# A change to a kernel

A Trainium2 kernel in raw Bass. Each change is traced through the code before it is run; then its result is given, and at the end why.

## The inputs

The reference program's inputs, by name, type and shape:

~~~text
x: float32 [3125, 256]
src: int32 [50000]
dst: int32 [50000]
L0_gnn_W: float32 [256, 256]
L0_gnn_att_src: float32 [4, 64]
L0_gnn_att_dst: float32 [4, 64]
L0_gnn_bias: float32 [256]
L0_mix_Wqkv: float32 [768, 256]
L0_mix_bqkv: float32 [768]
L0_mix_Wproj: float32 [256, 256]
L0_mix_bproj: float32 [256]
L0_mix_temperature: float32 [1, 8, 1, 1]
L0_ffn_Wg: float32 [8, 256]
L0_ffn_bg: float32 [8]
L0_ffn_W1: float32 [8, 1024, 256]
L0_ffn_b1: float32 [8, 1024]
L0_ffn_W2: float32 [8, 256, 1024]
L0_ffn_b2: float32 [8, 256]
~~~

## The kernel

This version passes the check below. Parts that the changes do not touch are left out, as marked.

~~~python
from contextlib import ExitStack, contextmanager
import concourse.bass as bass
from concourse import mybir
F32 = mybir.dt.float32
I32 = mybir.dt.int32
U32 = mybir.dt.uint32
BF16 = mybir.dt.bfloat16
U8 = mybir.dt.uint8
ALU = mybir.AluOpType
ACT = mybir.ActivationFunctionType
X = mybir.AxisListType.X
ds = bass.ds
P = 128
# ... lines 14 to 16 left out
GH, GD = 4, 64
MH, MD = 8, 32
NE, HID = 8, 1024
NT = -(-N // P)
TAIL = N - (NT - 1) * P
NP = NT * P
KD = D // P
HC = HID // P
AH = 2 * GH
# ... lines 26 to 32 left out
EP = 392
EPAD = EP * P
GE = 256
NG = EPAD // GE
NS = NG + NT - 1
TE = GE // P
NSP = 2 * P
SB = 2
# ... lines 41 to 48 stand in the diff
BIG = 1e30
TOPK = 2
JB = 4
# ... lines 52 to 59 left out
        self.eng, self.sem, self.n, self.i, self.per, self.k = eng, sem, 0, None, 0, 0
# ... lines 61 to 81 left out
        for part, lag in parts:
# ... lines 83 to 99 left out
def gps_layer(nc, x, src, dst, wcat, wgt, att_src, att_dst, gbias, bqkv, wpt, bproj, temp,
# ... lines 101 to 104 left out
    def sem(name):
        return ctx.enter_context(nc.semaphore(name))
    def dram(name, shape, dt=F32):
        return nc.dram_tensor(name, shape, dt, kind="Internal").ap()
    def ap(t, off, pairs):
        return bass.AP(t.tensor, t.offset + off, pairs)
    def rows(t, n, w, off=0):
        return ap(t, off, [[0, n], [1, w]])
    with ctx:
# ... lines 114 to 117 left out
        assert LC * LW == NT
        h_d = dram("h_d", [NP, D])
# ... lines 120 to 126 stand in the diff
        scr_d = dram("scr_d", [NG, GE * GH])
        dl_d = dram("dl_d", [NSP, GE], BF16)
        xn_d = dram("xn_d", [NP + P, D])
# ... lines 130 to 134 left out
        identf = sb("identf", [P, P])
# ... lines 136 to 139 left out
        iota_p = sb("iota_p", [P, 1])
        nas = sb("nas", [P, NT, AH])
        small = sb("small", [P, 612])
        A = arena[:, :]
        G = arena[:, AW:AW + GW]
        C = acc[:, :]
        S = small[:, :]
        def view(base, off, words, pat=None, **kw):
            v = base[:, off:off + words]
            return v.rearrange(pat, **kw) if pat else v
        AP0 = KD * NP
        W0 = AP0 + 11008
        RG0 = W0 + 2304
        OH0 = RG0 + NBUF * SB * TE * ACOL
        WM0 = OH0 + OB * SB * TE * P
        DL0 = WM0 + NS * TE * AH
# ... lines 156 to 186 left out
        ftc = [view(A, AP0 + g * 512, 512) for g in range(KD)]
        lcb = view(A, AP0 + 1024, 4 * P)
# ... lines 189 to 210 left out
        gb = [view(A, RG0 + u * SB * TE * ACOL, SB * TE * ACOL, "p (k c) -> p k c", c=ACOL) for u in range(NBUF)]
        oh = [view(A, OH0 + u * SB * TE * P, SB * TE * P, "p (k v) -> p k v", v=P) for u in range(OB)]
# ... lines 213 to 220 stand in the diff
        W2 = NE * KD * HID
        WEND = W2 + NE * HC * D
        W1P = 4
        assert KD * NP % W1P == 0 and (RG0 - KD * NP) % W1P == 0 and (WEND - RG0) % W1P == 0
# ... lines 225 to 234 left out
        FOFF = RG0
        FP = 2 * GH
        FM = 2 * JB
        NQ = P // JB
        EF = 328
        EI = EP - EF
        NM = EF * FP
        NHI = 112
        LB = 4
        lob = [view(A, AP0 + u * NM // 2, NM // 2).bitcast(BF16) for u in range(LB)]
        hib = [view(A, AP0 + LB * NM // 2 + u * NM // 4, NM // 4).bitcast(U8) for u in range(LB)]
        mskd = [view(A, FOFF + u * EF, EF) for u in range(FM)]
# ... lines 247 to 261 left out
        lo_b = view(A, o + 2 * EP, EP // 2).bitcast(BF16)
        hi_b = view(A, o + 2 * EP + 200, EP // 4).bitcast(U8)
        o += 2 * EP + 300
        fst = [view(A, o + u * EF, EF) for u in range(2)]
        o += 2 * EF
# ... lines 267 to 273 left out
        assert o <= RG0 + (NBUF - 2) * SB * TE * ACOL and LB * (NM // 2 + NM // 4) <= 9408
        QO = AP0 + 9408
# ... lines 276 to 283 left out
        sco = view(A, WM0, EP * GH, "p (h e) -> p h e", h=GH)
        scot = view(A, WM0 + EP * GH, EP * GH, "p (e h) -> p e h", h=GH)
        pn = [sb(f"pn{c}", [P, MD]) for c in range(NQC)]
        pn16 = sb("pn16", [P, MD])
# ... lines 288 to 296 stand in the diff
        fsrc = view(C, 5336, 2 * GE, "p (u w) -> p u w", u=2)
        fdl = view(C, 5848, 2 * GE, "p (u w) -> p u w", u=2)
        fdlb = view(C, 4312, GE).bitcast(BF16).rearrange("p (u w) -> p u w", u=2)
        sl_max = view(C, 0, 2 * GE * (GH + 1), "p (u w c) -> p u w c", u=2, c=GH + 1)
        sl_sco = view(C, 2744, 2 * GE * GH, "p (u w c) -> p u w c", u=2, c=GH)
        FL = 4800
        flag = view(C, FL, NS * TE)
        tables = sb("tables", [P, 2 * NS * TE])[:, :]
        dsc_i = view(tables, 0, EP).bitcast(I32)
        dsc = view(tables, EP, EP)
        tsrc = view(tables, 0, NS * TE).bitcast(I32)
        tdl = view(tables, NS * TE, NS * TE)
        dslot = view(A, RG0 + (NBUF - 2) * SB * TE * ACOL, NS * 12 // 2).bitcast(BF16).rearrange("p (q h s) -> p q h s", h=GH, q=3)
        adT = view(A, AP0 + 9472, GH * P)
        tselT = view(A, AP0 + 9984, 2 * P)
        tsel = view(A, AP0 + 10240, 2 * NT, "p (u t) -> p u t", u=2)
        dres = view(A, AP0 + 10292, 2 * NS, "p (h s) -> p h s", h=2)
        ts_row = sb("ts_row", [1, NSP], I32)
        ej_row = ts_row[:, 0:P]
        ps = ctx.enter_context(nc.psum_tensor("ps", [P, 8, 512], F32))
        psf = ps[:, :, :].rearrange("p b w -> p (b w)")
        SLOT_AT = (0, 9, 17)
        CHAIN = 24
        LOCAL = 40
# ... lines 321 to 333 stand in the diff
        def edges(step):
# ... lines 335 to 342 stand in the diff
            n = max(0, 2 * (r - KD) + slot)
            return min(n, NT)
# ... lines 345 to 364 left out
        s_hst = sem("h_rows_stored")
# ... lines 366 to 368 left out
        s_nrm = sem("norms")
        s_prep = sem("score_fetch_inputs")
        s_lod = sem("source_parts_stored")
        s_lol = [sem(f"source_parts_loaded{u}") for u in range(LB)]
# ... lines 373 to 376 left out
        s_fe = sem("score_rows_in_sbuf")
        s_scd = sem("score_rows_stored")
        s_scl = sem("edge_scores_loaded")
# ... lines 380 to 413 left out
        s_slt = sem("slot_rows_transposed")
# ... lines 415 to 422 stand in the diff
        s_dv = sem("destination_scores_read")
        s_wl = sem("log_weights")
# ... lines 425 to 475 left out
        s_slw = sem("slot_values_placed")
        s_dpu = sem("local_onehots_used")
# ... lines 478 to 510 left out
        has, mlog, slog, mtop, den, f1, f2 = (tail(NH, "p (t h) -> p t h", h=GH) for _ in range(7))
# ... lines 512 to 578 left out
        def _(sp):
# ... lines 580 to 584 left out
            full = E // EP
            def load_edges(t, v, done):
                for a, b in ((0, full - full % 16), (full - full % 16, full)):
                    sp.dma_start(v[a:b, :], t[a * EP:b * EP].rearrange("(p e) -> p e", e=EP)).then_inc(done, 16)
                sp.dma_start(v[full:full + 1, 0:E - full * EP],
                             t[full * EP:E].rearrange("(a e) -> a e", a=1)).then_inc(done, 16)
            sp.wait_ge(s_epad, 1)
# ... lines 592 to 611 stand in the diff
            sp.dma_start(dst_d.rearrange("g w -> (g w)").rearrange("(p e) -> p e", e=EP), dsc_i).then_inc(s_edst, 16)
            def load_parts(m):
                u = m % LB
                if m >= LB:
# ... lines 616 to 622 stand in the diff
            sp.dma_start(bqk_s, rows(bqkv, P, 2 * D)).then_inc(s_w, 16)
            sp.dma_start(bv_s, rows(bqkv, P, D, 2 * D)).then_inc(s_w, 16)
            sp.dma_start(tempb, rows(temp, P, MH)).then_inc(s_w, 16)
            for t in range(NT):
                sp.wait_ge(s_hrow, t + 1)
                sp.dma_start(h_d[t * P:(t + 1) * P, :], hrow[t][:, 0:D]).then_inc(s_hst, 16)
            for m in range(LB, NQ // 2):
# ... lines 630 to 634 left out
                if m % 4 == 2 and m > 2:
                    store_scores(m // 4 - 1)
                if m == 7:
                    sp.wait_ge(s_hst, 16 * NT)
# ... lines 639 to 656 stand in the diff
            sp.dma_start(wpt_s, wpt).then_inc(s_wpt, 16)
            sp.dma_start(bgb, rows(bg, P, NE)).then_inc(s_gw, 16)
            sp.dma_start(wg_s, wg).then_inc(s_gw, 16)
            sp.dma_start(b1_s[:, :], b1).then_inc(s_w2, 16)
            sp.wait_ge(s_hst, 16 * NT)
# ... lines 662 to 674 left out
            load_weights(KD * NP, RG0, W1P)
            sp.wait_ge(s_accd, NS)
            load_weights(RG0, WEND, W1P)
# ... lines 678 to 695 left out
        def _(pool):
# ... lines 697 to 726 left out
            def gather_scores(a, z):
                for g in range(a, z):
                    pool.indirect_dma_start(gat[:, g, :], None, asr_d,
                                            bass.IndirectOffsetOnAxis(gi[:, g:g + 1], 0)).then_inc(s_ga, 16)
# ... lines 731 to 735 left out
            for u in range(2):
                idx = bass.IndirectOffsetOnAxis(gs_i[:, u:u + 1], 0)
                pool.indirect_dma_start(sl_src[:, u, :], None, src_d, idx).then_inc(s_slg, 16)
# ... lines 739 to 745 stand in the diff
                if b >= NBUF:
                    pool.wait_ge(s_agg, SB * (b - NBUF + 1))
                for k in range(SB * TE):
                    j = b * SB * TE + k
                    pool.indirect_dma_start(gb[u][:, k, 0:D], None, h_d,
                                            bass.IndirectOffsetOnAxis(tsrc[:, j:j + 1], 0)).then_inc(s_gg[u], 16)
            pool.wait_ge(s_sh, 1)
            pool.wait_ge(s_mxd, 16)
            for u in range(2):
                idx = bass.IndirectOffsetOnAxis(gs_i[:, u:u + 1], 0)
# ... lines 756 to 758 left out
            for u in range(2):
                idx = bass.IndirectOffsetOnAxis(gs_i[:, u:u + 1], 0)
                pool.indirect_dma_start(sl_max[:, u].rearrange("p w c -> p (w c)"), None, max_d, idx).then_inc(s_slg, 16)
            pool.wait_ge(s_dpu, NL)
# ... lines 763 to 778 left out
            def load_tokens(j):
                if j >= XF:
                    pool.wait_ge(s_ft, j - XF + 1)
                pool.indirect_dma_start(xf[j % XF], None, xn_d,
                                        bass.IndirectOffsetOnAxis(pidx[:, j:j + 1], 0)).then_inc(s_fx[j % XF], 16)
# ... lines 784 to 799 left out
        def _(act):
# ... lines 801 to 844 left out
                A_.activation(below[t % CB], dsc, ACT.Sign, bias=edge0[:, t:t + 1], scale=-1.0, accum_out=cnt[:, t:t + 1])\
                  .then_inc(s_below, 1)
# ... lines 847 to 865 stand in the diff
                    act.wait_ge(s_agg, SB * (b - NBUF + 1))
                m = b * SB * TE
                A_.copy(gb[u][:, :, D:ACOL], wm[:, m:m + SB * TE, :])
            def scaled_messages(b):
# ... lines 870 to 872 left out
                for k in range(0 if b < early else KA, SB * TE):
# ... lines 874 to 881 left out
            def squares(t):
                u = t % 2
                act.wait_ge(s_prv, t + 1)
                if t:
                    act.wait_ge(s_ss, t)
                A_.activation(qksq, qk[u], ACT.Square).then_inc(s_sq, 1)
            def norms(t):
                u = t % 2
                act.wait_ge(s_ss, t + 1)
                if t >= 2:
                    act.wait_ge(s_qn, t - 1)
                A_.activation(rn[u], ssq[u], ACT.Sqrt).then_inc(s_nrm, 1)
            def wrap(t):
                u = t % XE
                act.wait_ge(s_qn, t + 1)
                A_.copy(ext[u][:, :, 2 * MD + 1:EW], ext[u][:, :, MD + 1:MD + 1 + SQ]).then_inc(s_kx, 1)
            def windows(t):
                act.wait_ge(s_kx, t + 1)
                if t:
                    act.wait_ge(s_phi, KD * t)
                else:
                    act.wait_ge(s_dv, NL // 2)
                A_.copy(kwin, ext[t % XE][:, :, MD + 1:EW]).then_inc(s_kp, 1)
# ... lines 905 to 911 left out
            def q_out(t):
                act.wait_ge(s_qt, t + 1)
                A_.copy(qT[:, :, t * P:(t + 1) * P], ps[:, 4, D:2 * D].rearrange("p (g n) -> p g n", g=KD)).then_inc(s_qtc, 1)
# ... lines 915 to 921 stand in the diff
                    A_.copy(w[:, k % 2, o:o + GH, :], v).then_inc(s_slw, 1)
# ... lines 923 to 933 stand in the diff
                slot_words(p, u, k)
# ... lines 935 to 940 stand in the diff
            act.wait_ge(s_slg, 16 * 8)
            A_.copy(C[:, 0:FL].rearrange("p (n c) -> p n c", n=20), under(zrow[:, 0:FL // 20], 20)).then_inc(s_accz, 1)
            q = (NT * ACOL - FL - NS * TE) // 8
            A_.copy(C[:, FL + NS * TE:].rearrange("p (n c) -> p n c", n=8), under(zrow[:, 0:q], 8)).then_inc(s_accz, 1)
            for i, q in enumerate((slice(0, HALF), slice(HALF, NS * TE))):
# ... lines 946 to 952 stand in the diff
                if 0 <= t - 3 < NT:
                    own_squares(t - 3)
                edge_columns(edges(step)[0:1])
                if 0 <= t - 1 < NT:
                    norms(t - 1)
                edge_columns(edges(step)[1:])
                if 0 <= t - 2 < NT:
                    windows(t - 2)
                if t < NT:
                    squares(t)
                if 0 <= t - 2 < NT:
                    q_out(t - 2)
            for step in range(S_T, S_A):
                edge_columns(edges(step))
# ... lines 967 to 1027 left out
        def _(pe):
            MM, TR = nc.tensor.matmul, nc.tensor.transpose
# ... lines 1030 to 1080 left out
            def collect(i):
                q, k = i // FP, i % FP
                pe.wait_ge(s_fm, (i + 1) * JB)
                if k == 0 and q >= 2:
                    pe.wait_ge(s_fe, q - 1)
# ... lines 1086 to 1115 left out
            for i in range(NQ + 1):
# ... lines 1117 to 1120 left out
                if i == CHAIN // JB - 1:
                    pe.wait_ge(s_below, NT)
                    MM(ps[:, 5, 256:288], onesf[:, :], cnt, start=True, stop=True).then_inc(s_side, 1)
# ... lines 1124 to 1144 left out
            def project(t):
                if t:
                    pe.wait_ge(s_prv, t)
                if t >= 3:
                    pe.wait_ge(s_qtc, t - 2)
                for o_, s in ((ps[:, 3, :], slice(0, 2 * D)), (ps[:, 4, 0:D], slice(2 * D, 3 * D))):
                    for k in range(KD):
                        last = MM(o_, xT[:, k, t * P:(t + 1) * P], wq_s[:, k, s], start=(k == 0), stop=(k == KD - 1))
                last.then_inc(s_prj, 1)
# ... lines 1154 to 1171 left out
            def q_T(t):
                u = t % 2
                if t + 2 < NT:
                    pe.wait_ge(s_prv, t + 3)
                elif t:
                    pe.wait_ge(s_qtc, t)
                pe.wait_ge(s_qn, t + 1)
                for g in range(KD):
                    last = TR(ps[:, 4, D + g * P:D + (g + 1) * P], qn[u][:, g * QC:(g + 1) * QC, :].rearrange("p h c -> p (h c)"),
                              identf[:, :])
                last.then_inc(s_qt, 1)
            def row_maxima():
                pe.wait_ge(s_sh, 1)
                pe.wait_ge(s_fe, 4)
                for q in range(2):
                    last = TR(ps[0:GH, 6, q * P:(q + 1) * P], chv[:, q, :], identf[:, :])
                last.then_inc(s_tr, 1)
            def carries():
                pe.wait_ge(s_sh, 2)
                for q, v in enumerate((links[0:GH, 0, :], links[0:GH, 2, :], heads_of[0:GH, 2, :])):
                    last = TR(ps[:, 6, 3 * P + q * GH:3 * P + (q + 1) * GH], v, identf[0:GH, 0:GH])
                last.then_inc(s_tr, 1)
            def local_scores(m):
                i = m // 2
                if m == 2:
                    pe.wait_ge(s_fe, 4)
                if m % 2 == 0 and i >= 2:
                    pe.wait_ge(s_dv, i - 1)
                pe.wait_ge(s_oht, m + 1)
                for s in range(LS):
# ... lines 1202 to 1208 stand in the diff
            def slot_words(p, u, k):
                if p >= 2:
                    pe.wait_ge(s_slw, p - 1)
                elif p == 0:
                    pe.wait_ge(s_b7, 1)
                for c in range(4 if k < 4 else TE):
                    if k < 2:
                        v = sl_max[:, u, k * P:(k + 1) * P, c]
                    elif k < 4:
# ... lines 1218 to 1227 stand in the diff
            carries()
            for m in range(2 * LOC_B, 2 * LOC_C):
                local_scores(m)
# ... lines 1231 to 1246 stand in the diff
                if 3 <= t < NT + 3:
                    sums(t - 3, (1,))
                if 0 <= t - 2 < NT:
                    q_T(t - 2)
                edge_sums(edges(step)[1:])
                if t < NT - 1:
                    project(t + 1)
            edge_sums(edges(S_T))
            pe.wait_ge(s_kvc, 1)
            pe.wait_ge(s_qtc, NT)
            for g in range(KD):
                for c in range(NQC):
                    last = TR(ps[:, 3 + g, c * P:(c + 1) * P], ftc[g][:, c * P:(c + 1) * P], identf[:, :])
            for c in range(2 * KD):
                last = TR(ps[:, 5, c * P:(c + 1) * P], lcb[:, c * P:(c + 1) * P], identf[:, :])
            last.then_inc(s_cft, 1)
            edge_sums(edges(S_T + 1))
            pe.wait_ge(s_kvc, 2)
            for g in range(KD):
                for c in range(NQC):
                    MM(ps[0:MD, 0, g * P:(g + 1) * P], pn[c][:, :], coef[g][:, c * P:(c + 1) * P], start=(c == 0), stop=False)
                last = MM(ps[0:MD, 0, g * P:(g + 1) * P], pn16[:, :], cf16[g], start=False, stop=True)
            last.then_inc(s_cft, 1)
            edge_sums(edges(S_T + 2))
# ... lines 1271 to 1280 left out
            def gram_products(r):
# ... lines 1282 to 1286 left out
                MM(ps[:, 5, 0:w], gram[g], qT[:, g, b * BW:b * BW + w], start=True, stop=True).then_inc(s_t, 1)
            def half_shifts(r):
# ... lines 1289 to 1291 left out
                MM(ps[:, 5, 0:w], pair16[:, :], qT[:, g, b * BW:b * BW + w], start=True, stop=True).then_inc(s_z16, 1)
            def denominators(r):
                w = width(r // KD)
                pe.wait_ge(s_z16s, r + 1)
                MM(ps[:, 5, 0:w], blocks[:, :], tq[r % 2][:, 0:w], start=True, stop=True).then_inc(s_dn, 1)
# ... lines 1297 to 1307 left out
            def use(n):
# ... lines 1309 to 1322 left out
                MM(ps[:, 4, 0:w], cf16[g], z16[:, 0:w], start=False, stop=True, skip_group_check=True).then_inc(s_y, 1)
# ... lines 1324 to 1362 left out
            MM(ps[:, 1, 0:NX], onesf[:, :], msum.rearrange("p t e -> p (t e)"), start=True, stop=True).then_inc(s_pre, 1)
            pe.wait_ge(s_sel, 3)
            MM(ps[0:1, 2, 0:P], ejc, identf[:, :], start=True, stop=True).then_inc(s_pre, 1)
# ... lines 1366 to 1405 left out
        def _(dve):
# ... lines 1407 to 1464 left out
            def source_parts():
# ... lines 1466 to 1471 left out
                V.tensor_copy(hi_b, part_i).then_inc(s_prep, 1)
# ... lines 1473 to 1489 left out
            def low_onehots(m):
                dve.wait_ge(s_lol[m % LB], 32 * (m // LB) + 32)
                V.tensor_scalar(lob[m % LB], lob[m % LB], iota_p[:, 0:1], None, ALU.is_equal).then_inc(s_ohl, 1)
# ... lines 1493 to 1496 left out
            V.tensor_copy(pn[0][0:MD, :], identf[0:MD, 0:MD]).then_inc(s_pairb, 1)
# ... lines 1498 to 1508 left out
            def slot_tables():
# ... lines 1510 to 1538 left out
                V.tensor_scalar(ends[0], dsc, dsc[:, 0:1], -BIG, ALU.not_equal, ALU.mult)
                V.tensor_scalar(ends[1], dsc, dsc[:, EP - 1:EP], -BIG, ALU.not_equal, ALU.mult)
                V.memset(fadd[:, 0:1], 0.0)
                V.memset(badd[:, EP - 1:EP], 0.0)
                V.tensor_copy(chv[:, 1, :], ap(dsc, EP - 1, [list(dsc.ap[0]), [0, GH]]))
                V.tensor_copy(chv[:, 2, :], ap(dsc, 0, [list(dsc.ap[0]), [0, GH]]))
                st(V.tensor_tensor(fadd[:, 1:EP], dsc[:, 1:EP], dsc[:, 0:EP - 1], ALU.is_equal))
                st(V.tensor_scalar(fadd[:, 1:EP], fadd[:, 1:EP], -1.0, BIG, ALU.add, ALU.mult))
                st(V.tensor_copy(badd[:, 0:EP - 1], fadd[:, 1:EP]))
                for u in range(2):
                    V.tensor_scalar(tsel[:, u, :], iota_f[:, 0:NT], ts_p[:, u:u + 1], None, ALU.is_equal)
# ... lines 1550 to 1557 left out
            R4, R5, R7 = (heads_of[0:GH, q, :] for q in range(3))
            n1 = P - 1
            def side(k):
                dve.wait_ge(s_side, k + 2)
                if k == 0:
                    V.tensor_copy(ts_row[:, :], ps[0:1, 5, 0:NSP]).then_inc(s_sided, 1)
                if k == 1:
# ... lines 1565 to 1570 stand in the diff
                    V.memset(M2, 0.0)
                    V.memset(R7, 0.0)
                    st(V.tensor_copy(heads_of[0:GH, 0:2, :], ps[0:GH, 5, 2 * P:4 * P].rearrange("p (q n) -> p q n", n=P)))
                    V.tensor_tensor(M0[:, 1:P], last_[:, 1:P], last_[:, 0:n1], ALU.is_equal)
                    V.tensor_tensor(M1[:, 1:P], first_[:, 1:P], last_[:, 0:n1], ALU.is_equal)
                    V.tensor_tensor(M2[:, 0:n1], first_[:, 0:n1], first_[:, 1:P], ALU.is_equal)
                    st(V.tensor_tensor(R7[:, 0:n1], last_[:, 0:n1], first_[:, 1:P], ALU.is_equal))
# ... lines 1578 to 1595 left out
            for n in range(P):
# ... lines 1597 to 1606 left out
                if n >= FM:
                    dve.wait_ge(s_fq, n // JB - 1)
                e = n % FP
                V.scalar_tensor_tensor(mskd[n % FM][0:NT * GH, :], hib[m % LB][0:NT * GH, e * EF:(e + 1) * EF], hi_of[0:NT * GH, 0:1],
                                       ps[0:NT * GH, n % 5, 0:EF], ALU.is_equal, ALU.mult).then_inc(s_fm, 1)
# ... lines 1612 to 1614 left out
            def heads(t):
                u = t % 2
                dve.wait_ge(s_prj, t + 1)
                if t >= VB:
                    dve.wait_ge(s_kv, KD * (t - VB + 1))
                V.tensor_tensor(vb[t % VB], ps[:, 4, 0:D], bv_s, ALU.add)
                if t >= 2:
                    dve.wait_ge(s_qn, t - 1)
                V.tensor_tensor(qk[u].rearrange("p h c -> p (h c)"), ps[:, 3, :], bqk_s, ALU.add).then_inc(s_prv, 1)
            def norms_a(t):
                dve.wait_ge(s_nrm, t + 1)
                return st.mark(V.reciprocal(rn[t % 2], rn[t % 2]))
            def squares_a(t):
                dve.wait_ge(s_sq, t + 1)
                return st.mark(V.tensor_reduce(ssq[t % 2], qksq, X, ALU.add))
            def norms_b(t, done):
                u = t % 2
                dve.wait_ge(v_step, done)
                return st.mark(V.tensor_tensor(rn[u][:, 0:MH], rn[u][:, 0:MH], tempb, ALU.mult))
            def squares_b(t, done):
                u = t % 2
                dve.wait_ge(v_step, done)
                V.tensor_tensor(ssq[u], ssq[u], ssmin, ALU.max).then_inc(s_ss, 1)
            def unit(t, done):
                u, x_ = t % 2, t % XE
                if t >= XE:
                    dve.wait_ge(s_kv, KD * (t - XE + 1))
                V.tensor_tensor(ext[x_][:, :, MD + 1:2 * MD + 1], qk[u][:, MH:2 * MH, :], over(rn[u][:, MH:2 * MH], MD), ALU.mult)
                dve.wait_ge(v_step, done)
                if t >= 2:
                    dve.wait_ge(s_qt, t - 1)
                V.tensor_tensor(qn[u], qk[u][:, 0:MH, :], over(rn[u][:, 0:MH], MD), ALU.mult).then_inc(s_qn, 1)
# ... lines 1647 to 1683 left out
            def edge_maxima():
                dve.wait_ge(s_scl, 16 * 4 * JB + 1)
                dve.wait_ge(s_dlst, 32)
                for h in range(GH):
                    ins = V.tensor_tensor_scan(fwd[:, :, h], fadd, sco[:, h, :], -BIG, ALU.add, ALU.max)
# ... lines 1689 to 1692 left out
                V.tensor_copy(chv[:, 0, :], mx5[:, EP - 1, 0:GH])
# ... lines 1694 to 1700 left out
            def carried_maxima():
# ... lines 1702 to 1704 left out
                V.tensor_scalar(mx5[:, EP - 1, GH:GH + 1], cin[:, 2, 0:1], -1.0, 1.0, ALU.mult, ALU.add)
                for q in range(2):
                    for h in range(GH):
                        ins = V.scalar_tensor_tensor(mx5[:, :, h], ends[q], cin[:, q, h:h + 1], mx5[:, :, h], ALU.add, ALU.max)
                    if q == 0:
# ... lines 1710 to 1717 stand in the diff
                V.tensor_reduce(dv[:, i * n:(i + 1) * n, :].rearrange("p m h -> p (m h)"),
                                ps[:, 5 + i % 2 * 2, 0:n * 12].rearrange("p (k q) -> p k q", q=3), X, ALU.add).then_inc(s_dv, 1)
            halves = (slice(0, HALF), slice(HALF, NS * TE))
            def score_logits(q):
                w0 = wm[:, q, 0:GH]
                st(V.tensor_tensor(w0, w0, dv[:, q, :], ALU.add))
                return V.scalar_tensor_tensor(w0, w0, 0.2, w0, ALU.mult, ALU.max)
            def log_weights(q):
                w0, w1, d = wm[:, q, 0:GH], wm[:, q, GH:AH], dv[:, q, :]
                st(V.tensor_tensor(d, d, w1, ALU.add))
# ... lines 1728 to 1741 stand in the diff
            for i in range(LOC_A):
                local_values(i)
            row_maxima()
            for m in range(2 * LOC_B, 2 * LOC_C):
                local_onehots(m)
# ... lines 1747 to 1771 stand in the diff
                    done = norms_b(t - 2, done)
                    unit(t - 2, done)
                if 0 <= t - 3 < NT:
                    pairs(t - 3, 0)
                if 0 <= t - 1 < NT:
                    summed = squares_a(t - 1)
                    squares_b(t - 1, summed)
                edge_batches(edges(step)[0:1])
                if 0 <= t - 3 < NT:
                    pairs(t - 3, 1)
                if t < NT:
                    heads(t)
                edge_batches(edges(step)[1:])
# ... lines 1785 to 2003 left out
def kernel(**inputs):
# ... lines 2005 to 2008 left out
    def chunks(w):
# ... lines 2010 to 2033 left out
~~~

## The check

Each version is built for the chip and then run in the instruction-level simulator with its race detector on. The run must end, and the outputs must be finite and agree with the reference within bounds. A version can fail by a data race, a semaphore race, a deadlock, NaN or inf, wrong values, a read of memory that it has not written, or a refusal by the build. The simulator fills memory that was never written with NaN and refuses most reads of bytes that still belong to an earlier tile.

## Change 1, to the kernel above

~~~diff
--- before.py
+++ after.py
@@ -41,8 +41,8 @@
 NBT = NS // SB
 NBUF, OB = 8, 3
 KA = 2
-EN, ED = 11, 14
-ER = 2
+CN, CD = 3, 2
+EN, ED = 67, 56
 assert NS % SB == 0 and NG * GE == EPAD
 ACOL = D + 2 * GH
 PAD_DST = 4096
@@ -120,7 +120,7 @@
         lo_d = dram("lo_d", [328 * P], BF16)
         hi_d = dram("hi_d", [328 * P], U8)
         asr_d = dram("asr_d", [P * NT, GH])
-        sc_d = dram("sc_d", [P, GH, 328])
+        sc_d = dram("sc_d", [4, P, 328])
         src_d = dram("src_d", [NG, GE], I32)
         dst_d = dram("dst_d", [NG, GE], I32)
         max_d = dram("max_d", [NG, GE * (GH + 1)])
@@ -213,8 +213,10 @@
         wm = view(A, WM0, NS * TE * AH, "p (m c) -> p m c", c=AH)
         LS = 10
         NL = NS // LS
-        DB = 6
-        dlb = [view(A, o_, 1280).bitcast(BF16) for o_ in (DL0, DL0 + 1280, RG0, RG0 + 1280, RG0 + 2560, RG0 + 3840)]
+        dlb = [view(b_, o_, 1280).bitcast(BF16) for b_, o_ in
+               ((A, DL0), (A, DL0 + 1280), (C, 0), (C, 2744), (A, RG0), (A, RG0 + 1280), (A, RG0 + 2560), (A, RG0 + 3840))]
+        dl_of = [m if m < 4 else (4, 5, 6, 7, 0, 1)[(m - 4) % 6] for m in range(NL)]
+        dl_use = [dl_of[:m].count(dl_of[m]) for m in range(NL)]
         assert NL * LS == NS and LS * GE // 2 == 1280 and 4 * 1280 <= (NBUF - 2) * SB * TE * ACOL
         w1_s = view(A, 0, NE * KD * HID, "p (e k n) -> p e k n", e=NE, k=KD)
         w2_s = view(A, NE * KD * HID, NE * HC * D, "p (e c n) -> p e c n", e=NE, c=HC)
@@ -288,9 +290,9 @@
         mx5 = view(C, 0, EP * (GH + 1), "p (e h) -> p e h", h=GH + 1)
         fadd = view(C, 1960, EP)
         badd = view(C, 2352, EP)
-        ends = [view(A, AP0 + 7872 + u * EP, EP) for u in range(2)]
+        ends = [view(A, RG0 + 7656 + u * EP, EP) for u in range(2)]
         links = view(A, OH0 + 908, 4 * P, "p (q n) -> p q n", n=P)
-        heads_of = view(A, AP0 + 8656, 3 * P, "p (q n) -> p q n", n=P)
+        heads_of = view(A, WM0 + 2 * EP * GH, 3 * P, "p (q n) -> p q n", n=P)
         fwd = view(C, 2744, EP * GH, "p (e h) -> p e h", h=GH)
         sl_src = view(C, 5336, 2 * GE, "p (u w) -> p u w", u=2).bitcast(I32)
         sl_dst = view(C, 5848, 2 * GE, "p (u w) -> p u w", u=2).bitcast(I32)
@@ -321,13 +323,13 @@
         EG = 18
         SIDE = (8, 10, 12, 13, 15, 17, 19)
         S_T = NT + 4
-        S_EDGE = 0
+        S_EDGE = 3
         S_A = S_T + 4
         S_END = S_A + ZR + 1
-        early = ER * (S_A - S_EDGE)
+        early = (S_T - S_EDGE) * CN // CD + S_A - S_T
         KW = MD + SQ
         kwin = ps[:, 5, 0:MH * KW].rearrange("p (h c) -> p h c", c=KW)
-        LOC_A, LOC_B, LOC_C = 2, 3, 4
+        LOC_A, LOC_B, LOC_C, LOC_D, LOC_E = 2, 3, 4, 5, 8
         HALF = NL // 2 * LS * TE
         SCO_WORDS = ((0, 2), (0, 3), (1, 2), (1, 3))
         MAX_WORDS = ((0, 0), (0, 1), (0, 4), (1, 0), (1, 1), (1, 4))
@@ -335,8 +337,10 @@
             def due(s):
                 if s < S_EDGE:
                     return 0
+                if s < S_T:
+                    return (s - S_EDGE) * CN // CD
                 if s < S_A:
-                    return ER * (s - S_EDGE)
+                    return (S_T - S_EDGE) * CN // CD + s - S_T
                 return min(NBT, early + (s - S_A) * EN // ED)
             return range(due(step), NBT if step == S_END - 1 else due(step + 1))
         def mixed(r, slot):
@@ -415,8 +419,8 @@
         s_slc = sem("slot_words_placed")
         s_dlst = sem("local_destinations_stored")
         s_accz = sem("accumulator_cleared")
-        s_dl = [sem(f"local_destinations_loaded{u}") for u in range(2)] + s_lol
-        DL_BASE = [0, 0] + [2 * 16 * (NQ // 2 // LB)] * LB
+        s_dl = [sem(f"local_destinations_loaded{u}") for u in range(4)] + s_lol
+        DL_BASE = [0, 0, 0, 0] + [2 * 16 * (NQ // 2 // LB)] * LB
         s_gg = [sem(f"rows_gathered{u}") for u in range(NBUF)]
         s_oht = sem("onehot_rows")
         s_dp = sem("destination_scores")
@@ -592,20 +596,17 @@
             load_edges(src, src_i, s_esrc)
             sp.wait_ge(s_epad, 2)
             load_edges(dst, dsc_i, s_edst_l)
-            def store_scores(q, chunks=range(JB)):
+            def store_scores(q):
                 sp.wait_ge(s_fe, q + 1)
-                for c in chunks:
-                    sp.dma_start(ap(sc_d, (c * NQ + q * FP) * GH * EF, [[EF, NQ], [1, EF]]),
-                                 fst[q % 2][c * NQ:(c + 1) * NQ, :]).then_inc(s_scd, 16)
-            def load_scores(q, chunks=range(JB)):
-                sp.wait_ge(s_scd, 16 * JB * (q + 1))
-                for c in chunks:
-                    a = c * NQ + q * FP
-                    sp.dma_start(sco[a:a + FP, :, 0:EF], sc_d[a:a + FP]).then_inc(s_scl, 16)
+                sp.dma_start(sc_d[q], fst[q % 2]).then_inc(s_scd, 16)
+            def load_scores(q):
+                sp.wait_ge(s_scd, 16 * (q + 1))
+                for c in range(JB):
+                    sp.dma_start(sco[q * NQ + c:(q + 1) * NQ:JB, :, 0:EF],
+                                 sc_d[q, c * NQ:(c + 1) * NQ, :].rearrange("(k h) e -> k h e", h=GH)).then_inc(s_scl, 16)
             sp.wait_ge(s_prep, 1)
-            for c in range(JB):
-                for t, v in ((lo_d, lo_b), (hi_d, hi_b)):
-                    sp.dma_start(ap(t, c * EF, [[JB * EF, NQ], [1, EF]]), v[c * NQ:(c + 1) * NQ, 0:EF]).then_inc(s_lod, 16)
+            for t, v in ((lo_d, lo_b), (hi_d, hi_b)):
+                sp.dma_start(t.rearrange("(p e) -> p e", e=EF), v[:, 0:EF]).then_inc(s_lod, 16)
             sp.wait_ge(s_esrc, 48)
             sp.dma_start(src_d.rearrange("g w -> (g w)").rearrange("(p e) -> p e", e=EP), src_i).then_inc(s_edst, 16)
             sp.wait_ge(s_edst_l, 48)
@@ -616,7 +617,7 @@
                     sp.wait_ge(s_fq, 2 * (m - LB + 1))
                 sp.dma_start(lob[u], rows(lo_d, P, NM, m * NM)).then_inc(s_lol[u], 16)
                 sp.dma_start(hib[u][0:NHI, :], rows(hi_d, NHI, NM, m * NM)).then_inc(s_lol[u], 16)
-            sp.wait_ge(s_lod, 16 * 2 * JB)
+            sp.wait_ge(s_lod, 16 * 2)
             for m in range(LB):
                 load_parts(m)
             sp.dma_start(wq_s, wcat[:, :, D:]).then_inc(s_w, 16)
@@ -639,18 +640,19 @@
                 if m % 4 == 3 and m > 3:
                     load_scores(m // 4 - 1)
             def load_locals(m):
-                if m >= DB:
-                    sp.wait_ge(s_dpu, m - DB + 1)
+                if dl_use[m]:
+                    sp.wait_ge(s_dpu, max(k for k in range(m) if dl_of[k] == dl_of[m]) + 1)
                 d = dl_d[m * LS:(m + 1) * LS, :]
-                sp.dma_start(dlb[m % DB], bass.AP(d.tensor, d.offset, [[0, P], [1, LS * GE]])).then_inc(s_dl[m % DB], 16)
+                sp.dma_start(dlb[dl_of[m]], bass.AP(d.tensor, d.offset, [[0, P], [1, LS * GE]])).then_inc(s_dl[dl_of[m]], 16)
             sp.wait_ge(s_dlst, 32)
-            load_locals(0)
-            load_locals(1)
-            store_scores(3, range(JB // 2))
-            load_scores(3, range(JB // 2))
+            for m in range(4):
+                load_locals(m)
+            store_scores(3)
+            load_scores(3)
+            sp.wait_ge(s_scl, 16 * JB * 4 + 1)
             sp.wait_ge(s_sided, 7)
             sp.wait_ge(s_fq, NQ)
-            for m in range(2, NL):
+            for m in range(4, NL):
                 load_locals(m)
             sp.dma_start(xn_d[NP:NP + P, :], zrow).then_inc(s_zero, 16)
             sp.wait_ge(s_wl, 2)
@@ -739,7 +741,7 @@
                 pool.indirect_dma_start(sl_dst[:, u, :], None, dst_d, idx).then_inc(s_slg, 16)
             gather_scores(EG, EI)
             pool.wait_ge(s_hst, 16 * NT)
-            pool.wait_ge(s_scd, 16 * 4 * JB)
+            pool.wait_ge(s_scd, 16 * 4)
             pool.wait_ge(s_sided, 7)
             def gather(b):
                 u = b % NBUF
@@ -847,19 +849,11 @@
             for q in range(4):
                 act.wait_ge(s_fq, FP * (q + 1))
                 if q >= 2:
-                    act.wait_ge(s_scd, 16 * JB * (q - 1))
+                    act.wait_ge(s_scd, 16 * (q - 1))
                 act.copy(fst[q % 2], ps[:, 6 + q % 2, 0:EF]).then_inc(s_fe, 1)
-            act.wait_ge(s_fe, 4)
-            for c in range(JB // 2, JB):
-                act.dma_start(ap(sc_d, (c * NQ + 3 * FP) * GH * EF, [[EF, NQ], [1, EF]]),
-                              fst[1][c * NQ:(c + 1) * NQ, :]).then_inc(s_scd, 16)
             act.wait_ge(s_ga, 16 * EI)
             act.wait_ge(s_hst, 16 * NT)
             A_.copy(sco[:, :, EF:EP], gat.rearrange("p g h -> p h g")).then_inc(s_scl, 1)
-            act.wait_ge(s_scd, 16 * JB * 4)
-            for c in range(JB // 2, JB):
-                a = c * NQ + 3 * FP
-                act.dma_start(sco[a:a + FP, :, 0:EF], sc_d[a:a + FP]).then_inc(s_scl, 16)
             def weight_columns(b):
                 u = b % NBUF
                 if b >= NBUF:
@@ -915,7 +909,7 @@
             def slot_words(p, u, k):
                 n = min(P, NS - u * P)
                 act.wait_ge(s_slt, p + 1)
-                v = ps[:, 3 + p % 2, :].rearrange("p (c s) -> p c s", s=P)[:, :, 0:n]
+                v = ps[:, (0, 2)[p % 2], :].rearrange("p (c s) -> p c s", s=P)[:, :, 0:n]
                 if k < 4:
                     o = (GH, 0)[k // 2]
                     w = wm[:, u * P * TE:(u * P + n) * TE, :].rearrange("p (s k) c -> p k c s", k=TE)
@@ -923,11 +917,14 @@
                 else:
                     f = flag[:, u * P * TE:(u * P + n) * TE].rearrange("p (s k) -> p k s", k=TE)
                     A_.copy(f, v[:, 0:TE, :]).then_inc(s_slw, 1)
+            squares(0)
             act.wait_ge(s_scl, 16 * 4 * JB + 1)
             A_.copy(scot, sco.rearrange("p h e -> p e h")).then_inc(s_sct, 1)
             act.wait_ge(s_sct, 1)
             act.dma_start(scr_d.rearrange("g w -> (g w)").rearrange("(p e) -> p e", p=P),
                           scot.rearrange("p e h -> p (e h)")).then_inc(s_mxd, 16)
+            norms(0)
+            squares(1)
             act.wait_ge(s_b7, 1)
             act.wait_ge(s_mxd, 16)
             for p, (u, k) in enumerate(SCO_WORDS):
@@ -935,6 +932,10 @@
             act.wait_ge(s_shr, 1)
             act.dma_start(max_d.rearrange("g w -> (g w)").rearrange("(p e) -> p e", p=P),
                           mx5.rearrange("p e h -> p (e h)")).then_inc(s_mxd, 16)
+            wrap(0)
+            norms(1)
+            squares(2)
+            q_out(0)
             for p, (u, k) in enumerate(MAX_WORDS):
                 slot_words(len(SCO_WORDS) + p, u, k)
             act.wait_ge(s_zrow, 1)
@@ -946,7 +947,8 @@
                 act.wait_ge(s_wl, i + 1)
                 A_.activation(wm[:, q, 0:GH], wm[:, q, 0:GH], ACT.Exp).then_inc(s_we, 1)
             act.wait_ge(s_we, 2)
-            for step in range(S_T):
+            windows(0)
+            for step in range(S_EDGE, S_T):
                 t = step
                 if 0 <= t - 2 < NT:
                     wrap(t - 2)
@@ -1202,7 +1204,7 @@
                     for k in range(TE):
                         j = s * TE + k
                         c = (m % 2 * LS * TE + j) * 12
-                        last = MM(ps[:, 5 + i % 2 * 2, c:c + 12], dlb[m % DB][:, j * P:(j + 1) * P],
+                        last = MM(ps[:, 5 + i % 2 * 2, c:c + 12], dlb[dl_of[m]][:, j * P:(j + 1) * P],
                                   dslot[:, :, :, m * LS + s].rearrange("p q h -> p h q"),
                                   start=True, stop=True)
                 last.then_inc(s_dpu, 1)
@@ -1218,10 +1220,12 @@
                         v = sl_sco[:, u, (k - 2) * P:(k - 1) * P, c]
                     else:
                         v = sl_max[:, u, c * P:(c + 1) * P, GH]
-                    last = TR(ps[:, 3 + p % 2, c * P:(c + 1) * P], v, identf[:, :])
+                    last = TR(ps[:, (0, 2)[p % 2], c * P:(c + 1) * P], v, identf[:, :])
                 last.then_inc(s_slt, 1)
+            project(0)
             for m in range(2 * LOC_A):
                 local_scores(m)
+            project(1)
             row_maxima()
             for m in range(2 * LOC_A, 2 * LOC_B):
                 local_scores(m)
@@ -1231,16 +1235,21 @@
             pe.wait_ge(s_slg, 16 * 6)
             for p, (u, k) in enumerate(SCO_WORDS):
                 slot_words(p, u, k)
-            for m in range(2 * LOC_C, NL):
+            for m in range(2 * LOC_C, 2 * LOC_D):
+                local_scores(m)
+            project(2)
+            q_T(0)
+            for m in range(2 * LOC_D, 2 * LOC_E):
                 local_scores(m)
             pe.wait_ge(s_slg, 16 * 8)
             for p, (u, k) in enumerate(MAX_WORDS):
                 slot_words(len(SCO_WORDS) + p, u, k)
+            for m in range(2 * LOC_E, NL):
+                local_scores(m)
             pe.wait_ge(s_slw, 10)
-            for step in range(S_T):
+            project(3)
+            for step in range(S_EDGE, S_T):
                 t = step
-                if t == 0:
-                    project(t)
                 if 3 <= t < NT + 3:
                     sums(t - 3, (0,))
                 edge_sums(edges(step)[0:1])
@@ -1565,6 +1574,7 @@
                     V.tensor_copy(adT[0:NT, :], ps[0:NT, 5, :]).then_inc(s_sided, 1)
                 if k == 2:
                     V.tensor_copy(tselT[0:NT, :], ps[0:NT, 5, 0:2 * P])
+                    dve.wait_ge(s_hst, 16 * NT)
                     last_, first_ = heads_of[0:GH, 0, :], heads_of[0:GH, 1, :]
                     V.memset(M0, 0.0)
                     V.memset(M1, 0.0)
@@ -1710,8 +1720,9 @@
                         st(ins)
                 ins.then_inc(s_shr, 1)
             def local_onehots(m):
-                dve.wait_ge(s_dl[m % DB], DL_BASE[m % DB] + 16 * (m // DB) + 16)
-                V.tensor_scalar(dlb[m % DB], dlb[m % DB], iota_p[:, 0:1], None, ALU.is_equal).then_inc(s_oht, 1)
+                u = dl_of[m]
+                dve.wait_ge(s_dl[u], DL_BASE[u] + 16 * dl_use[m] + 16)
+                V.tensor_scalar(dlb[u], dlb[u], iota_p[:, 0:1], None, ALU.is_equal).then_inc(s_oht, 1)
             def local_values(i):
                 n = 2 * LS * TE
                 dve.wait_ge(s_dpu, 2 * i + 2)
@@ -1728,14 +1739,15 @@
                 V.tensor_tensor(w1, w1, over(flag[:, q], GH), ALU.mult)
                 st(V.scalar_tensor_tensor(d, d, 0.2, d, ALU.mult, ALU.max))
                 V.tensor_tensor(w0, w0, d, ALU.subtract).then_inc(s_wl, 1)
-            def locals_of(a, z):
-                for m in range(2 * a, 2 * z):
-                    local_onehots(m)
-                for i in range(a, z):
-                    local_values(i)
+            for m in range(2):
+                local_onehots(m)
+            heads(0)
+            for m in range(2, 2 * LOC_A):
+                local_onehots(m)
+            dve.wait_ge(s_dpu, 2 * LOC_A)
             V.tensor_scalar(mx5[:, 0:EP - 1, GH], badd[:, 0:EP - 1], -1.0, None, ALU.is_lt)
-            for m in range(2 * LOC_A):
-                local_onehots(m)
+            squares_b(0, squares_a(0))
+            heads(1)
             edge_maxima()
             for m in range(2 * LOC_A, 2 * LOC_B):
                 local_onehots(m)
@@ -1747,25 +1759,38 @@
             carried_maxima()
             for i in range(LOC_A, LOC_C):
                 local_values(i)
-            for i in range(LOC_C, NL // 2):
+            for m in range(2 * LOC_C, 2 * LOC_D):
+                local_onehots(m)
+            done = norms_a(0)
+            done = norms_b(0, done)
+            unit(0, done)
+            squares_b(1, squares_a(1))
+            heads(2)
+            for i in range(LOC_D, LOC_E):
                 local_onehots(2 * i)
                 local_onehots(2 * i + 1)
-                if i > LOC_C:
+                local_values(i - 1)
+            local_values(LOC_E - 1)
+            dve.wait_ge(s_slw, 4)
+            dve.wait_ge(s_dv, LOC_E)
+            st(score_logits(halves[0]))
+            dve.wait_ge(s_slw, 10)
+            log_weights(halves[0])
+            for i in range(LOC_E, NL // 2):
+                local_onehots(2 * i)
+                local_onehots(2 * i + 1)
+                if i > LOC_E:
                     local_values(i - 1)
             local_values(NL // 2 - 1)
-            dve.wait_ge(s_slw, 4)
-            for q in halves:
-                ins = score_logits(q)
-            st(ins)
-            dve.wait_ge(s_slw, 10)
-            for q in halves:
-                log_weights(q)
+            dve.wait_ge(s_dv, NL // 2)
+            st(score_logits(halves[1]))
+            log_weights(halves[1])
             dve.wait_ge(s_wl, 2)
             V.memset(flag, 0.0).then_inc(s_accz, 1)
             dve.wait_ge(s_accz, 3)
             dve.wait_ge(s_zero, 16)
             dve.wait_ge(s_bias, NT)
-            for step in range(S_T):
+            for step in range(S_EDGE, S_T):
                 t = step
                 if 0 <= t - 2 < NT:
                     done = norms_a(t - 2)
~~~

### Trace

1. Hunks in order.
- Constants: ER gives way to CN/CD; EN/ED, S_EDGE, `early` and `due` change.
- `sc_d` becomes [4, P, 328].
- `dlb` grows from 6 to 8 slots, two in C at words 0 and 2744, indexed by `dl_of`/`dl_use`.
- `ends` moves to RG0+7656 and `heads_of` to WM0+3136.
- `s_dl` gets four own semaphores plus `s_lol`.
- SP: layouts of lo_d, hi_d and score traffic; new wait on `s_scl`. Pool and ACT `s_scd` counts shrink, and ACT loses half of the last quarter.
- `slot_words` moves from banks 3/4 to 0/2.
- Attention steps 0..2 are pulled before the main loop on PE, ACT and DVE; the half-0 log weights move earlier.
- DVE `side(2)` gains a wait on `s_hst`.

2. Sizes. NG = 392·128/256 = 196. NT*GH must fit NHI = 112, LOC_E = 8 needs NL//2 above 8, and NS must be a multiple of 10. These give NS = 220, NT = 25, NL = 22, NBT = 110 and TE = 2. ACOL = 264 follows from D = 256.

3. Are source parts and scores still the same edges? Old lo_d position n held partition (n%4)·32+n//4; now it holds partition n. `collect(i)` gathers n = 4i+c with i = 8q+k, into fst row 32c+4k+h. So that row belongs to edge partition 32q+4k+c. The load writes `sco[q * NQ + c:(q + 1) * NQ:JB, ...]`, whose k-th row is 32q+c+4k, from `sc_d[q, c * NQ:(c + 1) * NQ, :]` split "(k h)". For q=3, c=3 the rows are 99, 103, ..., 127, eight of them. Both sides are 8×4×328. The partition step is in dim 0, where the Trainium skill (DMA page) says a DMA takes its partition. Values agree.

4. Score counts. `s_scd` gets 16 per quarter, so pool's 16*4 is the total. ACT at q=2 needs 16. Could store 1 help to meet that wait before store 0 lands? `load_scores(0)` at m=7 waits 16 before `store_scores(1)` at m=10, so no. At q=3 the 32 is likewise separated. `s_scl` gets 4·4·16 = 256 plus 1 from ACT, and every wait is 257, the full total. `s_lod` gets 2·16.

5. Slots of locals: m 0..3 use 0..3, m 4..7 use 4..7, m=8→0, 9→1, 10→4, 14→0, 21→5. For m=10 the SP waits `s_dpu` 5, and DVE waits 128+16+16 = 160 on `s_lol[0]`. The base is 2·16·4 = 128. m=4 waits 144, m=8 waits 32 on `s_dl[0]`. No two loads on one semaphore are in flight, because each reload waits for use.

6. The C slots. dlb[2] is C 0..1280 and dlb[3] is C 2744..4024. mx5 is 0..1960, fwd 2744..4312, fadd and badd 1960..2744. Can DVE write mx5 while PE reads local 2 or 3? `dve.wait_ge(s_dpu, 2 * LOC_A)` = 4 precedes the mx5 write and `edge_maxima`. fadd and badd are not covered. sl_sco is gathered after `s_sh`, later still. Earlier tenants of those C words are in left-out lines.

7. RG0 slots 4..7 end at RG0+5120 and cover fst, and perhaps gat. The new `sp.wait_ge(s_scl, 16 * JB * 4 + 1)` follows store 3, load 3 and the ACT copy of gat; it covers them. Masks are covered by `s_fq`.

8. `ends`: dslot ends at RG0+6336+1320 = RG0+7656; ends runs to 8440, below 8448. gb[7] covers it. Row gathers sit after `pool.wait_ge(s_dpu, NL)`; the last one-hot is made by DVE after `carried_maxima` has read ends. Closed on the printed side; the earlier tenants of those words are not printed.

9. `heads_of`: WM0+3136..3520, exactly the end of wm (440·8). sco and scot end at 3136. ACT overwrites it with u=1 score words, which need `s_slt`, raised by PE after `carries()` read heads_of. `carries` itself waits `s_sh` 2 from DVE row_maxima. Earlier contents are guarded by `dve.wait_ge(s_hst, 16 * NT)`. Can that wait hang? SP issues all h stores before load_parts(4), which DVE needs for n ≥ 32; SIDE[2] = 12 in groups of four lies beyond that. No cycle is visible.

10. PSUM. `project(0)` writes banks 3 and 4 right after the matching loop. Have the DVE reads of `n % 5` finished? collect(31) waits `s_fm` 128, and each s_fm comes from the instruction that read the bank. Bank 0/2 writes by slot_words are behind the same wait; successive uses p-2 and p are separated by `s_slw` p-1. q_T(0) writes bank 4 upper columns after `s_prv` 3, so heads(2) has read bank 4. ACT reads it in q_out(0); project(3) waits `s_prv` 3 and `s_qtc` 1. `windows(0)` writes bank 5 only after `s_dv` 11.

11. Deadlock walk.
- PE: project(0), locals 0-3, project(1), row_maxima, locals 4-5, carries, 6-7, SCO, 8-9, project(2), q_T(0), 10-15, MAX, 16-21, project(3).
- DVE: one-hots 0-1, heads(0) (s_prj 1), 2-3, s_dpu 4, squares_a(0) needs s_sq 1. ACT `squares(0)` stands before its s_scl wait and needs only s_prv 1. heads(1) needs s_prj 2; project(1) needs s_prv 1.
- edge_maxima needs 257; SP reaches load 3 after four locals that wait on nothing more than `s_dlst`.
- ACT norms(0) needs s_ss 1, squares(1) needs s_prv 2; both are earlier in DVE.
- local 6 needs s_dv 2, given before row_maxima on DVE; local 8 needs 3, given after carried_maxima.
- DVE norms_a(0) needs s_nrm 1, already made. heads(2) needs project(2), behind SCO words, which ACT serves before s_shr. ACT wrap(0), norms(1), squares(2), q_out(0) need s_qn 1, s_ss 2, s_prv 3, s_qt 1. DVE and PE give all of them without MAX words.
- DVE waits s_slw 10 after one-hots 0..15; PE reaches MAX after local 15. local 16 needs s_dv 7, already 8. No cycle.

12. Log weights. Half 0 covers columns 0..220; LOC_E = 8 values cover 320, with `s_dv` 8 awaited. Half 1 waits 11. `s_wl` rises once per half, and ACT exponentiates half 0 while DVE works on half 1: disjoint columns. The C clear follows ACT's own MAX reads and `s_slg` 128; flag is C 4800..5240, which the two copies skip. The memset of flag follows s_wl 2.

13. Schedule. due(29) = 26·3//2 = 39, due(33) = 43 = early, and 110−43 = 67 matches EN. Steps 0..2 hold no edges, and per-tile work for t = 0,1,2 was replayed in the order of the old steps. All three loops restart at S_EDGE = 3. PE's project(3) matches old step 2.

14. Early heads need weights and biases loaded. No s_w wait stands between the old and new positions, so it is in left-out lines ahead of both. Whether vb, qk or ext overlay something live is also left out; `ends` and `heads_of` were vacated from AP0+7872..9040. lob and hib are finished when project(0) runs, since PE passed all of `collect`.

15. No printed line yields a fault. The riskiest access is the load of dlb[2] and dlb[3] over mx5 and fwd, closed by `dve.wait_ge(s_dpu, 2 * LOC_A)`. What remains is unseen tenants of C, RG0+7656 and the AP0 area, where a data race would be the failure. The forecast is a pass.

Verdict before the run: it passes the check (chance of passing: 73 in 100).

### Result

The version passed the check. It also gave the right result on a Trainium2 chip.

## Why change 1 passed

A near version failed with a semaphore race:

~~~text
SemaphoreRace: SP (I-209) waits for semaphore $142 edge_scores_loaded >= 256, which can be met part-way through SP (I-155) (incremented it to 16), SP (I-156) (incremented it to 32), SP (I-157) (incremented it to 48), SP (I-158) (incremented it to 64), SP (I-174) (incremented it to 80), SP (I-175) (incremented it to 96), SP (I-176) (incremented it to 112), SP (I-177) (incremented it to 128), SP (I-193) (incremented it to 144), SP (I-194) (incremented it to 160), SP (I-195) (incremented it to 176), SP (I-196) (incremented it to 192), Activation (I-2793) (incremented it to 193), SP (I-203) (incremented it to 209), SP (I-204) (incremented it to 225), SP (I-205) (incremented it to 241), SP (I-206 [cut]
~~~

From that version to this one (the hunks that bear on the fault; 19 others are left out):

~~~diff
--- before.py
+++ after.py
@@ -637,17 +641,17 @@
                     load_scores(m // 4 - 1)
             def load_locals(m):
-                if m >= DB:
-                    sp.wait_ge(s_dpu, m - DB + 1)
+                if dl_use[m]:
+                    sp.wait_ge(s_dpu, max(k for k in range(m) if dl_of[k] == dl_of[m]) + 1)
                 d = dl_d[m * LS:(m + 1) * LS, :]
-                sp.dma_start(dlb[m % DB], bass.AP(d.tensor, d.offset, [[0, P], [1, LS * GE]])).then_inc(s_dl[m % DB], 16)
+                sp.dma_start(dlb[dl_of[m]], bass.AP(d.tensor, d.offset, [[0, P], [1, LS * GE]])).then_inc(s_dl[dl_of[m]], 16)
             sp.wait_ge(s_dlst, 32)
-            load_locals(0)
-            load_locals(1)
+            for m in range(4):
+                load_locals(m)
             store_scores(3)
             load_scores(3)
-            sp.wait_ge(s_scl, 16 * JB * 4)
+            sp.wait_ge(s_scl, 16 * JB * 4 + 1)
             sp.wait_ge(s_sided, 7)
             sp.wait_ge(s_fq, NQ)
-            for m in range(2, NL):
+            for m in range(4, NL):
                 load_locals(m)
             sp.dma_start(xn_d[NP:NP + P, :], zrow).then_inc(s_zero, 16)
~~~

The easiest place to break is the reuse of score staging words by the local-destination buffers `dlb`. `dlb` slots 4 to 7 take RG0 to RG0+5120, so SP may reload there only once the score stores from `fst` and the mask reads are finished.

`s_scl` collects two kinds of increment: 16 loads of 16 from SP, in all 256, and a single 1 from ACT's `A_.copy(sco[:, :, EF:EP], ...)`. Nothing orders that 1 with SP's last loads. In the near version SP waited `16 * JB * 4`, which is 256. With ACT's 1 counted, 256 is reached when one load still owes an increment, and the message lists Activation's 193 between SP's 192 and 209.

This version waits `16 * JB * 4 + 1`, which is 257, the full total of all contributors, so no partial set can meet it. It also makes SP wait for ACT's read of `gat`.

The rule is the message's: a wait must not be met part-way through an increment. The Trainium skill's DMA page agrees that only the full count shows that all data landed. The kernel before the change had no such SP wait, and ACT and DVE already waited for `16 * 4 * JB + 1`. The other differing hunks play no part in that message.

The trace in hindsight. The forecast was right. Steps 4 and 7 decided it: step 4 totals 256 plus 1 and finds every wait at 257, and step 7 quotes the SP line. Step 15 ranks the C slots as riskiest instead, whereas the near run shows the `s_scl` count to be the fragile one.

False: step 5, "21→5". (21-4)%6 is 5, and entry 5 of the tuple is 1, so m=21 uses slot 1; the waits still hold.

Loose: step 13, "replayed in the order of the old steps". On ACT, old step 2 ran `windows(0)` before `squares(2)` and `q_out(0)`, and the new code runs it after both, behind the `s_we` wait. Its own waits are unchanged.

Step 2 does not force NT = 25 by the conditions it lists: 15 also gives NS = 210. The size of C excludes it.

Steps 6, 8, 9 and 14 rested partly on left-out lines, and step 7's "perhaps gat" was a guess. The pass settles those doubts for the simulator, and the chip gave the right result too.

To carry over. When a new wait is placed on a semaphore that DMAs and a compute engine both raise without mutual order, add up every contributor that is ordered neither after the wait nor after the increments it counts, and wait for the full total, here 257 and not the 256 of the DMAs alone.
